# A change to a kernel

A Trainium2 kernel in Tile for eight cores. Each change is traced through the code before it is run; then its result is given, and at the end why.

## The inputs

From the reference program:

~~~python
kernel_name = 'mk_conv_preact_d2_conv_nchw512_ab1c07'
_drawn_inputs = setup_float32
def setup_float32(seed: int = 0):
    np.random.seed(seed)
    _w = jnp.asarray
    def _rec_inputs():
        import jax
        import jax.numpy as jnp
        _gk = jax.random.key(0)
        x = -0.0002928 + 1 * jax.random.normal(jax.random.fold_in(_gk, 1), (8, 512, 32, 32), jnp.float32)
        return x
    x = _rec_inputs()
    def _L0_conv_setup():
        import jax, jax.numpy as jnp
        import numpy as np
        DIM = 512
        NUM_HEADS = 8
        KEY_DIM = 64
        VALUE_DIM = 64
        key = jax.random.key(0)
        k1, k2, k3, k4, k5 = jax.random.split(key, 5)
        s = DIM ** (-0.5)
        x = jax.random.normal(k1, (8, DIM, 32, 32), dtype=jnp.float32)
        query_proj = jax.random.normal(k2, (NUM_HEADS, KEY_DIM, DIM), dtype=jnp.float32) * s
        key_proj = jax.random.normal(k3, (DIM, KEY_DIM), dtype=jnp.float32) * s
        value_proj = jax.random.normal(k4, (DIM, VALUE_DIM), dtype=jnp.float32) * s
        out_proj = jax.random.normal(k5, (DIM, NUM_HEADS, VALUE_DIM), dtype=jnp.float32) * s
        return {'x': x, 'query_proj': query_proj, 'key_proj': key_proj, 'value_proj': value_proj, 'out_proj': out_proj}
    _L0_conv_all = _L0_conv_setup()
    _L0_conv_in = {k: v for k, v in _L0_conv_all.items() if k in ('query_proj', 'key_proj', 'value_proj', 'out_proj', )}
    del _L0_conv_all
    def _L1_conv_setup():
        import jax, jax.numpy as jnp
        import numpy as np
        key = jax.random.key(0)
        k1, k2, k3, k4, k5 = jax.random.split(key, 5)
        B, Cin, H, W = (64, 512, 28, 28)
        Cout, Rout, Rin, KH, KW = (512, 128, 128, 3, 3)
        scale = 0.05
        return {'x': jax.random.normal(k1, (B, Cin, H, W), dtype=jnp.float32), 'first_factor': jax.random.normal(k2, (Rin, Cin), dtype=jnp.float32) * scale, 'core_tensor': jax.random.normal(k3, (Rout, Rin, KH, KW), dtype=jnp.float32) * scale, 'last_factor': jax.random.normal(k4, (Cout, Rout), dtype=jnp.float32) * scale, 'bias': jax.random.normal(k5, (Cout,), dtype=jnp.float32) * scale}
    _L1_conv_all = _L1_conv_setup()
    _L1_conv_in = {k: v for k, v in _L1_conv_all.items() if k in ('first_factor', 'core_tensor', 'last_factor', 'bias', )}
    del _L1_conv_all
    return {
        "x": x,
        "L0_conv_query_proj": _L0_conv_in["query_proj"],
        "L0_conv_key_proj": _L0_conv_in["key_proj"],
        "L0_conv_value_proj": _L0_conv_in["value_proj"],
        "L0_conv_out_proj": _L0_conv_in["out_proj"],
        "L1_conv_first_factor": _L1_conv_in["first_factor"],
        "L1_conv_core_tensor": _L1_conv_in["core_tensor"],
        "L1_conv_last_factor": _L1_conv_in["last_factor"],
        "L1_conv_bias": _L1_conv_in["bias"],
    }
def setup_float32(seed=0):
    import zlib
    import numpy as np
    out = dict(_drawn_inputs(seed))
    spreads = {}
    factors = {}
    for name, (base, spread) in spreads.items():
        noise = np.random.default_rng([zlib.crc32(name.encode()), seed]).standard_normal(out[name].shape)
        drawn = base * np.exp(spread * noise) if base else spread * noise
        out[name] = jnp.asarray(drawn.astype(out[name].dtype))
    for name, factor in factors.items():
        out[name] = (out[name] * factor).astype(out[name].dtype)
    return out
def setup_inputs():
    return {k: jnp.asarray(v).astype(jnp.bfloat16) for k, v in setup_float32(0).items()}
~~~

## The kernel

This version passes the check below.

~~~python
import numpy as np
import ml_dtypes
import concourse.bass as bass
import concourse.tile as tile
from concourse import mybir
from concourse.libnrt import (
    PhysicalAddress,
    get_dma_mask_from_physical,
    logical_to_physical_core_id,
)
F32 = mybir.dt.float32
BF16 = mybir.dt.bfloat16
ACT = mybir.ActivationFunctionType
ALU = mybir.AluOpType
def input_shard_spec():
    return {"x": (("core_a", "core_b", "hbm"), None, None, None)}
def kernel(tc: tile.TileContext, ins: dict, outs: list) -> None:
    nc = tc.nc
    out = outs[0]
    x = ins["x"][0].rearrange("(t p) h w -> p t (h w)", p=128)
    wq = ins["L0_conv_query_proj"].rearrange("h k d -> (h k) d").rearrange("(c p) d -> p c d", p=128)
    wk = ins["L0_conv_key_proj"].rearrange("(t p) k -> p t k", p=128)
    wv = ins["L0_conv_value_proj"].rearrange("(t p) k -> p t k", p=128)
    wo = ins["L0_conv_out_proj"].rearrange("d h v -> d (h v)").rearrange("(t p) e -> p t e", p=128)
    ff = ins["L1_conv_first_factor"]
    core = ins["L1_conv_core_tensor"].rearrange("p q a b -> p q (a b)")
    lf = ins["L1_conv_last_factor"].rearrange("(t p) r -> p t r", p=128)
    bias = ins["L1_conv_bias"].rearrange("(t p) -> p t", p=128)
    ident_np = np.eye(128, dtype=np.float32).astype(ml_dtypes.bfloat16)
    group_np = np.kron(np.eye(8), np.full((16, 16), 1.0 / 16)).astype(np.float32)
    ident_d = nc.inline_tensor(ident_np, name="ident_c")
    group_d = nc.inline_tensor(group_np, name="group_c")
    with (
        tc.tile_pool(name="const", bufs=1) as cp,
        tc.tile_pool(name="pp", bufs=3) as pp,
        tc.tile_pool(name="small", bufs=4) as sp,
        tc.tile_pool(name="psS", bufs=2, space=bass.MemoryType.PSUM) as psS,
        tc.tile_pool(name="psO", bufs=1, space=bass.MemoryType.PSUM) as psO,
        tc.tile_pool(name="psM", bufs=2, space=bass.MemoryType.PSUM) as psM,
    ):
        fixed = tc.manual_schedule(engines={mybir.EngineType.PE})
        fixed.__enter__()
        nc.scalar.preload_act_table_set("natural_log_exp_and_others")
        res = cp.tile([128, 8, 4, 1024], BF16, name="res")
        collective = tc.collective(replica_groups=[list(range(8))], shared_outs=[res[:]], sems=4)
        cc_ = collective.__enter__()
        x_sb = cp.tile([128, 4, 1024], BF16, name="x_sb")
        for t in (0, 2):
            nc.sync.dma_start(out=x_sb[:, t, :], in_=x[:, t, :])
            nc.scalar.dma_start(out=x_sb[:, t + 1, :], in_=x[:, t + 1, :])
        wq_n = cp.tile([128, 4, 512], BF16, name="wq_n")
        nc.sync.dma_start(out=wq_n[:], in_=wq)
        ident = cp.tile([128, 128], BF16, name="ident")
        nc.gpsimd.dma_start(out=ident[:], in_=ident_d[:, :])
        group = cp.tile([128, 128], F32, name="group")
        nc.gpsimd.dma_start(out=group[:], in_=group_d[:, :])
        wkk = cp.tile([128, 4, 128], BF16, name="wkk")
        nc.sync.dma_start(out=wkk[:, :, 0:64], in_=wk)
        wv_n = cp.tile([128, 4, 64], BF16, name="wv_n")
        nc.sync.dma_start(out=wv_n[:], in_=wv)
        wo_n = cp.tile([128, 4, 512], BF16, name="wo_n")
        nc.sync.dma_start(out=wo_n[:], in_=wo)
        ff_n = cp.tile([128, 512], BF16, name="ff_n")
        nc.sync.dma_start(out=ff_n[:], in_=ff[:, :])
        lf_n = cp.tile([128, 4, 128], BF16, name="lf_n")
        nc.sync.dma_start(out=lf_n[:], in_=lf)
        core_n = cp.tile([128, 128, 9], BF16, name="core_n")
        nc.sync.dma_start(out=core_n[:], in_=core)
        bias_b = cp.tile([128, 4], BF16, name="bias_b")
        with nc.allow_non_contiguous_dma(reason="512 bias words"):
            nc.sync.dma_start(out=bias_b[:], in_=bias)
        eps = cp.tile([128, 1], F32, name="eps")
        nc.vector.memset(eps[:], 1e-5)
        shift = cp.tile([128, 1], F32, name="shift")
        nc.vector.memset(shift[:], 0.0)
        v_sb = cp.tile([128, 8, 65], BF16, name="v_sb")
        nc.gpsimd.memset(v_sb[:, :, 64:65], 1.0)
        rpad = cp.tile([128, 34, 34], BF16, name="rpad")
        nc.gpsimd.memset(rpad[:], 0.0)
        nc.gpsimd.tensor_copy(out=wkk[:, :, 64:128], in_=wkk[:, :, 0:64])
        bias_sb = cp.tile([128, 4], F32, name="bias_sb")
        nc.gpsimd.tensor_copy(out=bias_sb[:], in_=bias_b[:])
        def channel_stats(stats, t, src_halves, name):
            bn = sp.tile([128, 2, 6], F32, name="bn_" + name)
            for j in range(2):
                nc.vector.bn_stats(out=bn[:, j, :], in_=src_halves[j])
            mv = sp.tile([128, 2], F32, name="mv_" + name)
            nc.vector.bn_aggr(out=mv[:], in_=bn[:])
            nc.vector.tensor_copy(out=stats[:, t, 0:1], in_=mv[:, 0:1])
            nc.vector.scalar_tensor_tensor(
                out=stats[:, t, 1:2], in0=mv[:, 0:1], scalar=mv[:, 0:1], in1=mv[:, 1:2],
                op0=ALU.mult, op1=ALU.add,
            )
        def channel_stats_act(stats, t, src, name):
            junk = pp.tile([128, 1024], BF16, name="junk_" + name, bufs=1)
            nc.scalar.activation(
                out=junk[:], in_=src, func=ACT.Square, scale=1.0 / 32.0, accum_out=stats[:, t, 1:2]
            )
            junk2 = pp.tile([128, 1024], BF16, name="junk2_" + name, bufs=1)
            nc.scalar.activation(
                out=junk2[:], in_=src, func=ACT.Copy, scale=1.0 / 1024.0, accum_out=stats[:, t, 0:1]
            )
        def group_norm_coeffs(stats, k, name):
            ps = psM.tile([128, k, 2], F32, name="ps_" + name, tag="m")
            nc.tensor.matmul(ps[:], lhsT=group[:], rhs=stats, start=True, stop=True)
            mean = sp.tile([128, k], F32, name="mean_" + name)
            nc.vector.tensor_copy(out=mean[:], in_=ps[:, :, 0])
            var = sp.tile([128, k], F32, name="var_" + name)
            nc.vector.tensor_tensor(out=var[:], in0=mean[:], in1=mean[:], op=ALU.mult)
            nc.vector.tensor_tensor(out=var[:], in0=ps[:, :, 1], in1=var[:], op=ALU.subtract)
            scale = sp.tile([128, k], F32, name="scale_" + name)
            nc.scalar.activation(out=scale[:], in_=var[:], func=ACT.Ln, bias=eps[:])
            nc.scalar.activation(out=scale[:], in_=scale[:], func=ACT.Exp, scale=-0.5)
            return mean, scale
        stats1 = cp.tile([128, 4, 2], F32, name="stats1")
        channel_stats(stats1, 0, [x_sb[:, 0, 0:512], x_sb[:, 0, 512:1024]], "a")
        channel_stats_act(stats1, 1, x_sb[:, 1, :], "a")
        for t in (2, 3):
            channel_stats(stats1, t, [x_sb[:, t, 0:512], x_sb[:, t, 512:1024]], "a")
        wqT = cp.tile([128, 4, 512], BF16, name="wqT")
        pq16 = psS.tile([128, 4, 512], BF16, name="ps")
        for t in range(4):
            for c in range(4):
                nc.tensor.transpose(pq16[:, t, c * 128:(c + 1) * 128], wq_n[:, c, t * 128:(t + 1) * 128], ident[:])
        nc.scalar.copy(out=wqT[:, 0:2, :], in_=pq16[:, 0:2, :])
        nc.scalar.copy(out=wqT[:, 2:4, :], in_=pq16[:, 2:4, :])
        mean1, scale1 = group_norm_coeffs(stats1[:], 4, "a")
        nbias1 = sp.tile([128, 4], F32, name="nbias1")
        nc.vector.scalar_tensor_tensor(
            out=nbias1[:], in0=mean1[:], scalar=-1.0, in1=scale1[:], op0=ALU.mult, op1=ALU.mult
        )
        woT = cp.tile([128, 4, 512], BF16, name="woT")
        ffT = cp.tile([128, 4, 128], BF16, name="ffT")
        lfT = cp.tile([128, 4, 128], BF16, name="lfT")
        coreT = cp.tile([128, 9, 128], BF16, name="coreT")
        po16 = psS.tile([128, 4, 512], BF16, name="ps")
        for c in range(4):
            for t in range(4):
                nc.tensor.transpose(po16[:, c, t * 128:(t + 1) * 128], wo_n[:, t, c * 128:(c + 1) * 128], ident[:])
        nc.scalar.copy(out=woT[:], in_=po16[:])
        xn = cp.tile([128, 4, 1024], BF16, name="xn")
        for t in range(4):
            nc.vector.tensor_scalar(
                out=xn[:, t, 0:512], in0=x_sb[:, t, 0:512], scalar1=mean1[:, t:t + 1], scalar2=scale1[:, t:t + 1],
                op0=ALU.subtract, op1=ALU.mult,
            )
        for t in range(4):
            nc.vector.tensor_scalar(
                out=xn[:, t, 512:1024], in0=x_sb[:, t, 512:1024], scalar1=mean1[:, t:t + 1],
                scalar2=scale1[:, t:t + 1], op0=ALU.subtract, op1=ALU.mult,
            )
        kk = cp.tile([128, 1024], BF16, name="kk")
        q_sb = cp.tile([128, 4, 1024], BF16, name="q_sb")
        def project_k(j):
            pk = psM.tile([128, 512], F32, name="pk", tag="m")
            for t in range(4):
                nc.tensor.matmul(pk[:], lhsT=wkk[:, t, :], rhs=xn[:, t, j * 512:(j + 1) * 512], start=t == 0, stop=t == 3)
                if t < 3:
                    yield
            nc.vector.tensor_copy(out=kk[:, j * 512:(j + 1) * 512], in_=pk[:])
        def project_q_pair(g, u):
            pq = psM.tile([128, 2, 256], F32, name="pq", tag="m")
            for i in range(2):
                for t in range(4):
                    c = 2 * g + i
                    nc.tensor.matmul(
                        pq[:, i, :], lhsT=wqT[:, t, c * 128:(c + 1) * 128], rhs=xn[:, t, u * 256:(u + 1) * 256],
                        start=t == 0, stop=t == 3,
                    )
                    if t % 2 == 1 and (i, t) != (1, 3):
                        yield
            nc.vector.tensor_copy(out=q_sb[:, 2 * g:2 * g + 2, u * 256:(u + 1) * 256], in_=pq[:])
        def project_q(c, j):
            pq = psM.tile([128, 512], F32, name="pqj", tag="m")
            for t in range(4):
                nc.tensor.matmul(
                    pq[:], lhsT=wqT[:, t, c * 128:(c + 1) * 128], rhs=xn[:, t, j * 512:(j + 1) * 512],
                    start=t == 0, stop=t == 3,
                )
                if t < 3:
                    yield
            nc.vector.tensor_copy(out=q_sb[:, c, j * 512:(j + 1) * 512], in_=pq[:])
        def project_v(half):
            pv = psM.tile([128, 4, 64], F32, name="pv", tag="m")
            for i in range(4):
                m = half * 4 + i
                for t in range(4):
                    nc.tensor.matmul(
                        pv[:, i, :], lhsT=xn[:, t, m * 128:(m + 1) * 128], rhs=wv_n[:, t, :],
                        start=t == 0, stop=t == 3,
                    )
                if i < 3:
                    yield
            nc.vector.tensor_copy(out=v_sb[:, half * 4:half * 4 + 4, 0:64], in_=pv[:])
        def run(gen):
            for _ in gen:
                pass
        def conv_weights(part):
            if part == 0:
                pt = psO.tile([128, 9, 128], BF16, name="po")
                for i in range(9):
                    nc.tensor.transpose(pt[:, i, :], core_n[:, :, i], ident[:])
                nc.vector.tensor_copy(out=coreT[:], in_=pt[:])
            else:
                src, dst = (ff_n, ffT) if part == 1 else (lf_n, lfT)
                pt = psM.tile([128, 4, 128], BF16, name="ptw", tag="m")
                for t in range(4):
                    sl = src[:, t * 128:(t + 1) * 128] if part == 1 else src[:, t, :]
                    nc.tensor.transpose(pt[:, t, :], sl, ident[:])
                nc.vector.tensor_copy(out=dst[:], in_=pt[:])
            yield
        x1 = cp.tile([128, 4, 1024], BF16, name="x1")
        xn2 = cp.tile([128, 4, 1024], BF16, name="xn2")
        stats2 = cp.tile([128, 4, 2], F32, name="stats2")
        rpart = cp.tile([128, 1024], F32, name="rpart")
        steps = [(u, g, m) for u in range(4) for g in range(2) for m in range(8)]
        scores = {}
        def emit_scores(s):
            u, g, m = s
            ps = psS.tile([128, 2, 512], F32, name="ps")
            for cc in range(2):
                for e in range(2):
                    nc.tensor.matmul(
                        ps[:, e, cc * 256:(cc + 1) * 256],
                        lhsT=kk[e * 64:(e + 1) * 64, m * 128:(m + 1) * 128],
                        rhs=q_sb[e * 64:(e + 1) * 64, 2 * g + cc, u * 256:(u + 1) * 256], start=True, stop=True,
                    )
            scores[s] = ps
        def transpose_o(o_sb, oT, g):
            pt = psM.tile([128, 512], BF16, name="pto", tag="m")
            for cc in range(2):
                for i in range(2):
                    nc.tensor.transpose(
                        pt[:, (cc * 2 + i) * 128:(cc * 2 + i + 1) * 128],
                        o_sb[:, cc * 2 + i, :, :].rearrange("p e v -> p (e v)"), ident[:]
                    )
            nc.vector.tensor_copy(out=oT[:, 2 * g:2 * g + 2, :].rearrange("p c n -> p (c n)"), in_=pt[:])
            yield
        def project_out(oT, u, par):
            px = psM.tile([128, 512], F32, name="px", tag="m")
            for c in range(4):
                nc.tensor.matmul(px[:], lhsT=oT[:, c, par::2], rhs=woT[:, c, :], start=c == 0, stop=c == 3)
                if c < 3:
                    yield
            cols = slice(par * 512, (par + 1) * 512)
            nc.vector.tensor_tensor(out=x1[:, u, cols], in0=px[:], in1=x_sb[:, u, cols], op=ALU.add)
        def norm2(u):
            channel_stats(stats2, u, [x1[:, u, 0:512], x1[:, u, 512:1024]], "b")
            mean2, scale2 = group_norm_coeffs(stats2[:, u:u + 1, :], 1, "b")
            nc.vector.tensor_scalar(
                out=xn2[:, u, :], in0=x1[:, u, :], scalar1=mean2[:, 0:1], scalar2=scale2[:, 0:1],
                op0=ALU.subtract, op1=ALU.mult,
            )
            yield
        def partial_r(j):
            pr = psM.tile([128, 512], F32, name="prp", tag="m")
            for t in range(3):
                nc.tensor.matmul(pr[:], lhsT=ffT[:, t, :], rhs=xn2[:, t, j * 512:(j + 1) * 512], start=t == 0, stop=t == 2)
                if t < 2:
                    yield
            nc.vector.tensor_copy(out=rpart[:, j * 512:(j + 1) * 512], in_=pr[:])
        queue = []
        def add_extra(gen, ready, deadline):
            queue.append([False, ready, deadline, gen])
        def run_extras(n, budget):
            while queue:
                due = any(item[2] <= n for item in queue)
                if budget <= 0 and not due:
                    return
                open_items = [item for item in queue if item[0]]
                if not open_items:
                    open_items = [item for item in queue if item[1] <= n]
                if not open_items:
                    return
                item = min(open_items, key=lambda it: it[2])
                item[0] = True
                budget -= 1
                if next(item[3], "end") == "end":
                    queue.remove(item)
        run(project_k(0))
        run(project_q_pair(0, 0))
        emit_scores(steps[0])
        emit_scores(steps[1])
        run(project_v(0))
        run(project_k(1))
        add_extra(project_v(1), 0, 2)
        add_extra(project_q_pair(1, 0), 0, 5)
        add_extra(conv_weights(1), 1, 17)
        add_extra(conv_weights(2), 1, 18)
        add_extra(project_q_pair(0, 1), 0, 13)
        add_extra(project_q_pair(1, 1), 0, 21)
        for c in range(4):
            add_extra(project_q(c, 1), 0, 29 if c < 2 else 37)
        run(conv_weights(0))
        oT = po = None
        for n, s in enumerate(steps):
            u, g, m = s
            if m == 0:
                if g == 0:
                    oT = pp.tile([128, 4, 256], BF16, name="oT", bufs=2)
                po = psO.tile([128, 2, 512], F32, name="po")
            p = pp.tile([128, 2, 512], BF16, name="p")
            nc.scalar.activation(out=p[:], in_=scores.pop(s)[:], func=ACT.Exp, bias=shift[:])
            if n + 2 < len(steps):
                emit_scores(steps[n + 2])
            for e in range(2):
                for i in range(4):
                    nc.tensor.matmul(
                        po[:, e, i * 65:(i + 1) * 65], lhsT=p[:, e, i * 128:(i + 1) * 128], rhs=v_sb[:, m, :],
                        start=m == 0 and i == 0, stop=m == 7 and i == 3, skip_group_check=True,
                    )
            if m == 7:
                po4 = po[:, :, 0:260].rearrange("p e (i v) -> p e i v", v=65)
                rec = sp.tile([128, 2, 4], F32, name="rec")
                nc.vector.reciprocal(out=rec[:], in_=po4[:, :, :, 64])
                o_sb = pp.tile([128, 4, 2, 64], BF16, name="o_sb", bufs=2)
                nc.vector.tensor_tensor(
                    out=o_sb[:].rearrange("p i e v -> p e i v"), in0=po4[:, :, :, 0:64],
                    in1=rec[:].unsqueeze(3).to_broadcast([128, 2, 4, 64]), op=ALU.mult,
                )
                add_extra(transpose_o(o_sb, oT, g), n + 2, n + 5)
                if g == 1:
                    add_extra(project_out(oT, u, 0), n + 3, n + 12)
                    add_extra(project_out(oT, u, 1), n + 4, n + 13)
                    add_extra(norm2(u), n + 5, n + 15)
                    if u == 2:
                        add_extra(partial_r(0), n + 12, n + 100)
                        add_extra(partial_r(1), n + 12, n + 101)
            run_extras(n, 1)
        run_extras(1000, 1000)
        assert not queue
        for j in range(2):
            pr = psM.tile([128, 512], F32, name="pr", tag="m")
            nc.tensor.matmul(pr[:], lhsT=ffT[:, 3, :], rhs=xn2[:, 3, j * 512:(j + 1) * 512], start=True, stop=True)
            nc.vector.tensor_tensor(
                out=rpad[:, 1 + 16 * j:17 + 16 * j, 1:33], in0=pr[:].rearrange("p (a b) -> p a b", b=32),
                in1=rpart[:, j * 512:(j + 1) * 512].rearrange("p (a b) -> p a b", b=32), op=ALU.add,
            )
        y_sb = cp.tile([128, 1024], BF16, name="y_sb")
        for j in range(2):
            py = psM.tile([128, 512], F32, name="py", tag="m")
            for a in range(9):
                dy, dx = a // 3, a % 3
                nc.tensor.matmul(
                    py[:], lhsT=coreT[:, a, :], rhs=rpad[:, 16 * j + dy:16 * j + dy + 16, dx:dx + 32],
                    start=a == 0, stop=a == 8,
                )
            nc.scalar.copy(out=y_sb[:, j * 512:(j + 1) * 512], in_=py[:])
        mine = [cp.tile([128, 1024], BF16, name=f"mine{d}") for d in range(4)]
        for d in range(4):
            for j in range(2):
                pz = psM.tile([128, 512], F32, name="pz", tag="m")
                nc.tensor.matmul(
                    pz[:], lhsT=lfT[:, d, :], rhs=y_sb[:, j * 512:(j + 1) * 512], start=True, stop=True
                )
                nc.vector.scalar_tensor_tensor(
                    out=mine[d][:, j * 512:(j + 1) * 512], in0=pz[:], scalar=bias_sb[:, d:d + 1],
                    in1=x1[:, d, j * 512:(j + 1) * 512], op0=ALU.add, op1=ALU.add,
                )
        fixed.__exit__(None, None, None)
        for d in range(4):
            for arm in tc.SwitchCoreId([mybir.EngineType.Pool, mybir.EngineType.SP, mybir.EngineType.Activation], n=256):
                rank = arm.logical % 8
                base = arm.logical - rank
                phys0 = logical_to_physical_core_id(base, arm.node_id_4)
                if rank == 0:
                    if d == 0:
                        cc_.wait_entry_barrier(synchronizes=[res[:]])
                    total = 0
                    for r in range(1, 8):
                        src = logical_to_physical_core_id(base + r, arm.node_id_4)
                        total += bin(get_dma_mask_from_physical(src, phys0)).count("1")
                    nc.sync.dma_start(
                        out=out[0, d * 128:(d + 1) * 128].rearrange("p h w -> p (h w)"), in_=mine[d][:]
                    )
                    cc_.wait_inc(cc_.sems[d], total, acquire=[res[:, :, d, :]])
                    for r in range(1, 8):
                        eng = nc.sync if r % 2 else nc.scalar
                        eng.dma_start(
                            out=out[r, d * 128:(d + 1) * 128].rearrange("p h w -> p (h w)"),
                            in_=res[:, r, d, :],
                        )
                else:
                    pa = PhysicalAddress.from_phys(phys0)
                    cc_.remote_dma(
                        res[:, rank, d, :], mine[d][:], remote_sem=cc_.sems[d], pid=pa.pnc, routing_id=pa.rid,
                        dma_engine_mask=get_dma_mask_from_physical(arm.pa.phys, phys0),
                    )
        collective.__exit__(None, None, None)
~~~

## The check

Each version is built for the chip and then run in the instruction-level simulator with its race detector on. The run must end, and the outputs must be finite and agree with the reference within bounds. A version can fail by a data race, a semaphore race, a deadlock, NaN or inf, wrong values, a read of memory that it has not written, or a refusal by the build. The simulator fills memory that was never written with NaN and refuses most reads of bytes that still belong to an earlier tile. Tile gives a tile its slot at its first write; tiles of one tag take their slots in the order in which the code first writes them, while other ready work may be reordered; a deadlock over slots is found when the kernel is built.

## Change 1, to the kernel above

~~~diff
--- before.py
+++ after.py
@@ -71,8 +71,6 @@
             nc.sync.dma_start(out=bias_b[:], in_=bias)
         eps = cp.tile([128, 1], F32, name="eps")
         nc.vector.memset(eps[:], 1e-5)
-        shift = cp.tile([128, 1], F32, name="shift")
-        nc.vector.memset(shift[:], 0.0)
         v_sb = cp.tile([128, 8, 65], BF16, name="v_sb")
         nc.gpsimd.memset(v_sb[:, :, 64:65], 1.0)
         rpad = cp.tile([128, 34, 34], BF16, name="rpad")
@@ -292,41 +290,72 @@
         for c in range(4):
             add_extra(project_q(c, 1), 0, 29 if c < 2 else 37)
         run(conv_weights(0))
-        oT = po = None
-        for n, s in enumerate(steps):
-            u, g, m = s
-            if m == 0:
-                if g == 0:
-                    oT = pp.tile([128, 4, 256], BF16, name="oT", bufs=2)
-                po = psO.tile([128, 2, 512], F32, name="po")
-            p = pp.tile([128, 2, 512], BF16, name="p")
-            nc.scalar.activation(out=p[:], in_=scores.pop(s)[:], func=ACT.Exp, bias=shift[:])
-            if n + 2 < len(steps):
-                emit_scores(steps[n + 2])
-            for e in range(2):
-                for i in range(4):
+        outputs = {}
+        pending = []
+        def finish_quad(u, g, n):
+            po = outputs.pop((u, g))
+            po4 = po[:, :, 0:260].rearrange("p e (i v) -> p e i v", v=65)
+            rec = sp.tile([128, 2, 4], F32, name="rec")
+            nc.vector.reciprocal(out=rec[:], in_=po4[:, :, :, 64])
+            o_sb = pp.tile([128, 4, 2, 64], BF16, name="o_sb", bufs=2)
+            nc.vector.tensor_tensor(
+                out=o_sb[:].rearrange("p i e v -> p e i v"), in0=po4[:, :, :, 0:64],
+                in1=rec[:].unsqueeze(3).to_broadcast([128, 2, 4, 64]), op=ALU.mult,
+            )
+            if g == 0:
+                outputs[u] = pp.tile([128, 4, 256], BF16, name="oT", bufs=2)
+            oT = outputs[u]
+            add_extra(transpose_o(o_sb, oT, g), n + 1, n + 4)
+            if g == 1:
+                add_extra(project_out(oT, u, 0), n + 2, n + 12)
+                add_extra(project_out(oT, u, 1), n + 2, n + 13)
+                add_extra(norm2(u), n + 5, n + 15)
+                if u == 2:
+                    add_extra(partial_r(0), n + 12, n + 100)
+                    add_extra(partial_r(1), n + 12, n + 101)
+        def accumulate(step, half, p, first, last):
+            u, g, m = step
+            if first:
+                outputs[u, g] = psO.tile([128, 2, 512], F32, name="po")
+            po = outputs[u, g]
+            for i in range(4):
+                for r in range(2):
+                    e = half ^ r
+                    rows = slice(r * 64, (r + 1) * 64)
                     nc.tensor.matmul(
-                        po[:, e, i * 65:(i + 1) * 65], lhsT=p[:, e, i * 128:(i + 1) * 128], rhs=v_sb[:, m, :],
-                        start=m == 0 and i == 0, stop=m == 7 and i == 3, skip_group_check=True,
-                    )
-            if m == 7:
-                po4 = po[:, :, 0:260].rearrange("p e (i v) -> p e i v", v=65)
-                rec = sp.tile([128, 2, 4], F32, name="rec")
-                nc.vector.reciprocal(out=rec[:], in_=po4[:, :, :, 64])
-                o_sb = pp.tile([128, 4, 2, 64], BF16, name="o_sb", bufs=2)
-                nc.vector.tensor_tensor(
-                    out=o_sb[:].rearrange("p i e v -> p e i v"), in0=po4[:, :, :, 0:64],
-                    in1=rec[:].unsqueeze(3).to_broadcast([128, 2, 4, 64]), op=ALU.mult,
-                )
-                add_extra(transpose_o(o_sb, oT, g), n + 2, n + 5)
-                if g == 1:
-                    add_extra(project_out(oT, u, 0), n + 3, n + 12)
-                    add_extra(project_out(oT, u, 1), n + 4, n + 13)
-                    add_extra(norm2(u), n + 5, n + 15)
-                    if u == 2:
-                        add_extra(partial_r(0), n + 12, n + 100)
-                        add_extra(partial_r(1), n + 12, n + 101)
-            run_extras(n, 1)
+                        po[:, e, i * 65:(i + 1) * 65], lhsT=p[rows, e, i * 128:(i + 1) * 128], rhs=v_sb[rows, m, :],
+                        start=first and i == 0, stop=last and i == 3, skip_group_check=True,
+                    )
+        total_units = 16
+        done_units = 0
+        hold = -1
+        n = -1
+        while True:
+            n += 1
+            if n < len(steps):
+                s = steps[n]
+                p = pp.tile([128, 2, 512], BF16, name="p", bufs=5)
+                nc.scalar.activation(out=p[:], in_=scores.pop(s)[:], func=ACT.Exp)
+                pending += [(s, 0, p), (s, 1, p)]
+                if n + 2 < len(steps):
+                    emit_scores(steps[n + 2])
+            if n >= len(steps) and not pending:
+                break
+            for unit in list(pending):
+                step, half, p = unit
+                if half != n % 2 or n <= hold:
+                    continue
+                if any(other[0][:2] != step[:2] for other in pending[:pending.index(unit)]):
+                    continue
+                pending.remove(unit)
+                done_units += 1
+                accumulate(step, half, p, done_units == 1, done_units == total_units)
+                if done_units == total_units:
+                    done_units = 0
+                    hold = n
+                    finish_quad(step[0], step[1], n)
+            if n % 2 == 1:
+                run_extras(n, 2)
         run_extras(1000, 1000)
         assert not queue
         for j in range(2):
~~~

### Trace

1. The hunks in order.
 - Hunk 1 drops `shift` and its memset.
 - Hunk 2a: `finish_quad` takes over the reciprocal, `o_sb`, `oT` and `add_extra` work, with new ready and deadline numbers.
 - Hunk 2b: `accumulate` splits each P·V matmul into two 64-row matmuls. They write `po` (tag "po", two banks, `e` selecting the bank).
 - Hunk 2c: the loop keeps a `pending` list, gives `p` five slots, issues one `half` per trip, and runs `run_extras(n, 2)` on odd n only.

2. Does Exp without `bias=shift[:]` lack an operand? `nc.scalar.activation(out=scale[:], in_=scale[:], func=ACT.Exp, scale=-0.5)` already takes Exp without a bias. The removed bias was 0.0, so the value is unchanged, and no other line reads `shift`. Closed.

3. Does the split cover the contraction? Half 0 gives r=0→e=0 on rows 0–63 and r=1→e=1 on rows 64–127. Half 1 gives r=0→e=1 and r=1→e=0. Over both halves each `e` gets both row blocks. The operands `p[rows,...]` and `v_sb[rows, m, :]` start at the same partition, 0 or 64, both legal tile positions. The ones column is summed by halves too, so the denominator is complete.

4. The loop by hand.
 - n=0: (0,0), one unit done.
 - n=1: (0,1),(1,1). n=2: (1,0),(2,0). Two per trip through n=7 makes 15.
 - n=8: (7,0) is the sixteenth; `hold = 8` keeps (8,0) back in that trip.
 - n=9: (8,1),(9,1) open the next group. n=10: (8,0),(9,0),(10,0). n=15 reaches 15, and n=16 finishes with (15,0).
 - The groups finish at 8, 16, …, 64. At n=64 pending holds (63,0); n=65 breaks. The count of 16 is exact and no unit mixes groups.

5. Start flags: on the first unit, i=0 starts both r, hence both banks, even when that unit has half 1 (n=9). A start clears bits for the whole bank over all four quadrants, since M is 128. Columns i=1..3 then find clear bits and overwrite; later units add. No second start falls inside a group. Closed.

6. Are extras still emitted before their readers, with odd trips only?
 - `project_v(1)` takes four calls: two at n=1, two at n=3. `v_sb[:, 4]` is first read at n=4 by (4,0).
 - `project_q_pair(1,0)`: deadline 5, forced to its end at n=5; steps[8] is emitted at n=6.
 - Deadlines 13, 21, 29 and 37 are all odd and force completion one trip before the scores emitted at 14, 22, 30 and 38.
 
 All close.

7. Output extras.
 - The first transpose (ready 9, deadline 12) runs at n=11, behind the open `project_q_pair(0,1)`. The g=1 one runs at 17.
 - `project_out(oT,0,0)` runs at 23–25, the other at 29, `norm2(0)` at 31.
 - For u=2: transposes at 43 and 49, projections at 51–57, `norm2(2)` at 61, `partial_r(0)` opened at 63.
 - The drain finishes it, then takes u=3 in deadline order, 68, 76, 77, 79, and then `partial_r(1)`.
 
 Each reader follows its writer.

8. Slots. `p` of step 8 is last read at n=10, and with five slots it is reused at n=13. `oT` of u=2 is first written at 43, after u=0's last projection at 29. `o_sb` with two slots is transposed before the second following quad. Only one generator is open at a time, so tag "m" with two slots holds one open tile. The next `po` write waits for `finish_quad`'s vector reads, which do not wait on it. No cycle appears. SBUF growth is two more 2 KiB slots less the 32-byte slot of `shift`, small against well over 20 KiB left.

9. Bank use by row tiles. Rows 0–63 and 64–127 are different row tiles, and the Trainium skill's PSUM page says two TensorE writes from different row tiles of one tiling mode into one bank × quadrant at once raise a collision. Inside one unit, r=0 writes bank `half` and r=1 the other bank; units of one half repeat that mapping. So inside a trip there is no shared bank.

10. Between trips the mapping flips: after half 0, row tile 1 owned bank 1; then row tile 0 writes bank 1. What separates them? Normally `emit_scores(steps[n + 2])` stands first in the next trip. Its four 256-column matmuls use row tile e=0, e=1, e=0, e=1. The e=1 ones must follow the old row-tile-1 matmul on the same rows, and starts are in program order, so the new row-tile-0 matmul comes after the old write. The middle trips, such as 9→10, are covered.

11. The last trips lack that separator: `if n + 2 < len(steps)` holds only to n=61.
 - 61→62: `run_extras(61, 2)` issues the `norm2(2)` full-row matmul. Separated.
 - 62→63: n=62 is even, so `if n % 2 == 1` skips the extras; n=63 emits no scores; no group ends at 62.
 - 63→64: `partial_r(0)` issues full-row matmuls at 63. Separated.

12. The 62→63 pair exactly. n=62 issues (61,0),(62,0); the last matmul is i=3, r=1, e=1: rows 64–127 into bank 1. n=63 issues (62,1) first: i=0, r=0, e=1: rows 0–63 into bank 1. They are adjacent in the PE order fixed by `manual_schedule`. The second needs `p` of step 62, already read by (62,0), so no Exp wait falls between.

13. Does queue order protect this pair? The TensorE page says matmuls in distinct row groups run concurrently with starts about 4 ns apart; program order of start and end does not prevent overlap. Both have 65 columns over all four quadrants, so they write the same bank × quadrants while overlapping. Their columns differ, 195–259 against 0–64, but the collision is by bank. Same-engine queue order adds no semaphore here. The suspicion stands.

14. Weighing: arithmetic, flags, extras and slots close. The one open fault is the unsplit 62→63 junction, two row tiles writing bank 1 of `po` back to back. On the chip it is a collision; the remaining doubt is whether the simulator models the overlap at this single junction. The forecast is a PSUM bank conflict, with a pass as the alternative.

Verdict before the run: it fails with a data race (chance of passing: 42 in 100).

### Result

The version failed with a data race.

~~~text
concourse.bass_interp.WorkerRaceCondition: Worker process crashed during simulation: 1 (exit code 1), 2 (exit code 1), 3 (exit code 1), 4 (exit code 1), 5 (exit code 1), 6 (exit code 1), 7 (exit code 1), 8 (exit code 1)
Worker 1 raised bass_rust.PsumBankConflict: PSUM bank conflict (core 0): PE WRITE(po_316) and the earlier PE WRITE(po_316) both use PSUM bank 5, partitions 0-31, and nothing orders them: the earlier instruction is PE instruction #187 and engine PE is only synchronized with PE instructions through #163. PSUM collision: two Tensor Engine matmuls from different row tiles (stationary operands at SBUF partitions 64 and 0, tiling mode 64x128) write the same PSUM bank quadrant (partitions 0-127 and 0-127) without ordering. The PE array runs different row tiles of one tiling mode concurrently; on trn2 [cut]
Prior Instruction I-324 :  PE Matmult out=[dt.float32@po_316_set+707:[[1024, 128], [1, 65]]] in=[dt.bfloat16@v_sb_146_set+33280:[[520, 64], [1, 65]], dt.bfloat16@p_309_set+66432:[[1024, 64], [1, 128]]] start_tensor_calc=False stop_tensor_calc=False tile_size=(64, 128) tile_position=(64, 0) ldweights=False  layer=timed_kernel
Current Instruction I-332 :  PE Matmult out=[dt.float32@po_316_set+512:[[1024, 128], [1, 65]]] in=[dt.bfloat16@v_sb_146_set:[[520, 64], [1, 65]], dt.bfloat16@p_309_set+512:[[1024, 64], [1, 128]]] start_tensor_calc=False stop_tensor_calc=False tile_size=(64, 128) tile_position=(0, 0) ldweights=False  layer=timed_kernel
Prior Instruction Traceback:
File "kernel.py", line 352, in kernel
accumulate(step, half, p, done_units == 1, done_units == total_units)
File "kernel.py", line 325, in accumulate
nc.tensor.matmul(
~~~

## Trying a fix

Prior I-324 and current I-332 both read p_309 and write po_316. `+707` is 512 + 195, so bank 1, i=3; rows 64-127, block m=0: unit (0,0), r=1, at n=0. `+512` is bank 1, i=0, from rows 0-63: unit (0,1), r=0, at n=1. `e = half ^ r` swapped the banks. Step 10 wrongly lets `emit_scores` separate them: its 64-row matmuls share the 64x128 mode. So every flip is exposed, not only 62→63. The message is cut after "on trn2"; likely only a mode change orders row tiles. A repair must separate each unit from the last. Four accumulators would need two more banks, and none is free. Making each unit's i=0 product full-row, for `e = half`, separates every unit without extra products.

~~~diff
--- before.py
+++ after.py
@@ -319,5 +319,9 @@
                 outputs[u, g] = psO.tile([128, 2, 512], F32, name="po")
             po = outputs[u, g]
-            for i in range(4):
+            nc.tensor.matmul(
+                po[:, half, 0:65], lhsT=p[:, half, 0:128], rhs=v_sb[:, m, :],
+                start=first, stop=False, skip_group_check=True,
+            )
+            for i in range(1, 4):
                 for r in range(2):
                     e = half ^ r
@@ -325,5 +329,5 @@
                     nc.tensor.matmul(
                         po[:, e, i * 65:(i + 1) * 65], lhsT=p[rows, e, i * 128:(i + 1) * 128], rhs=v_sb[rows, m, :],
-                        start=first and i == 0, stop=last and i == 3, skip_group_check=True,
+                        start=first and i == 1 and r == 1, stop=last and i == 3, skip_group_check=True,
                     )
         total_units = 16
~~~

Each unit now opens with a 128-row matmul, so a mode change stands at every flip. The two units of a step supply i=0 for both banks once. The full matmul starts bank `half`; i=1, r=1 starts the other, once each per group; its later i=0 write finds clear bits and overwrites. No space is added. The main risk is that the detector does not take a mode change as ordering, since #163 may instead rest on the `coreT` copy's wait. Chance of passing: 77 in 100.

The patched version failed with a data race.

~~~text
concourse.bass_interp.WorkerRaceCondition: Worker process crashed during simulation: 1 (exit code 1), 2 (exit code 1), 3 (exit code 1), 4 (exit code 1), 5 (exit code 1), 6 (exit code 1), 7 (exit code 1), 8 (exit code 1)
Worker 1 raised bass_rust.PsumBankConflict: PSUM bank conflict (core 0): PE WRITE(po_316) and the earlier PE WRITE(po_316) both use PSUM bank 5, partitions 0-31, and nothing orders them: the earlier instruction is PE instruction #185 and engine PE is only synchronized with PE instructions through #163. PSUM collision: two Tensor Engine matmuls from different row tiles (stationary operands at SBUF partitions 64 and 0, tiling mode 64x128) write the same PSUM bank quadrant (partitions 0-127 and 0-127) without ordering. The PE array runs different row tiles of one tiling mode concurrently; on trn2 [cut]
[cut]
~~~

### A second try, on top of the first

The first try found the right pair; its patch fell short. A unit now has 1 + 6 matmuls, 14 PE instructions with weight loads, so #172-#185 are n=0's unit and #185 its last, r=1 into bank 1. The current matmul, rows 0-63 in the same mode, likely the i=1 one at n=1, follows the full-row matmul, yet PE stays synchronized through #163, the last `core_n` transpose, which the `coreT` copy waited for. So a mode change orders nothing here. Both tracebacks are cut. `e = half ^ r` can stop choosing the bank: row tile r then owns bank r. All its partial sums need 8 * 65 = 520 of 512 columns, so i=3 stays full-row, at column 390 of bank e; six tiled blocks take 390, in all 455. `finish_quad` then adds the banks.

~~~diff
--- before.py
+++ after.py
@@ -295,5 +295,14 @@
         def finish_quad(u, g, n):
             po = outputs.pop((u, g))
-            po4 = po[:, :, 0:260].rearrange("p e (i v) -> p e i v", v=65)
+            acc = pp.tile([128, 2, 4, 65], F32, name="acc", bufs=2)
+            nc.vector.tensor_copy(
+                out=acc[:, :, 0:3, :], in_=po[:, 0, 0:390].rearrange("p (e i v) -> p e i v", e=2, v=65)
+            )
+            nc.vector.tensor_tensor(
+                out=acc[:, :, 0:3, :], in0=po[:, 1, 0:390].rearrange("p (e i v) -> p e i v", e=2, v=65),
+                in1=acc[:, :, 0:3, :], op=ALU.add,
+            )
+            nc.vector.tensor_copy(out=acc[:, :, 3, :], in_=po[:, :, 390:455])
+            po4 = acc[:]
             rec = sp.tile([128, 2, 4], F32, name="rec")
             nc.vector.reciprocal(out=rec[:], in_=po4[:, :, :, 64])
@@ -320,14 +329,15 @@
             po = outputs[u, g]
             nc.tensor.matmul(
-                po[:, half, 0:65], lhsT=p[:, half, 0:128], rhs=v_sb[:, m, :],
+                po[:, half, 390:455], lhsT=p[:, half, 384:512], rhs=v_sb[:, m, :],
                 start=first, stop=False, skip_group_check=True,
             )
-            for i in range(1, 4):
+            for i in range(3):
                 for r in range(2):
                     e = half ^ r
                     rows = slice(r * 64, (r + 1) * 64)
                     nc.tensor.matmul(
-                        po[:, e, i * 65:(i + 1) * 65], lhsT=p[rows, e, i * 128:(i + 1) * 128], rhs=v_sb[rows, m, :],
-                        start=first and i == 1 and r == 1, stop=last and i == 3, skip_group_check=True,
+                        po[:, r, (e * 3 + i) * 65:(e * 3 + i + 1) * 65],
+                        lhsT=p[rows, e, i * 128:(i + 1) * 128], rhs=v_sb[rows, m, :],
+                        start=first and i == 0 and r != half, stop=last and i == 2, skip_group_check=True,
                     )
         total_units = 16
~~~

No bank of `po` now sees two row tiles of the 64x128 mode. Full-row and tiled writes still share banks, but the last run passed such pairs before it stopped. Each bank gets one start: the full matmul in bank `half`, i=0 in the other. Each vector instruction reads `po` through one input only. `acc` adds 2 x 2080 bytes, well within the space. Left are the four-dimensional views and a slip that the race hid. Chance of passing: 85 in 100.

The patched version passed the check.

The run confirms that binding row tile r to bank r cures the reported race; it was not run on a chip. The patch gives up row tiling for i=3, a quarter of P·V, and adds vector work in `finish_quad`. Try 1's "every flip is exposed" is too wide: at 8→9 `po` waits for `finish_quad`'s reads. Its "A repair must separate each unit from the last" is too strict: the patch that passed separates no units and only stops the row tiles from swapping banks. Its "likely only a mode change orders row tiles" guessed at left-out text, and the next run refuted it for the checker; "likely the i=1 one" is also inferred.

## Why change 1 failed

The rule comes from the PSUM page of the Trainium skill and from the message: different row tiles of one tiling mode must not write one bank quadrant unordered. Queue order is not enough for that, and the first try's run shows that a full-row matmul between the two writes is not enough for the checker either.

Before the change each P·V matmul used all 128 rows, so `po` never saw two row tiles. The score matmuls are row-tiled, but there row tile e always writes bank e of its own `ps`.

On a chip the named pair is unclear, since four score matmuls intervene. The bare flip at 62→63 would collide by the PSUM page (not run).

The trace in hindsight. The forecast was right. Steps 9 and 10 found the mechanism, the bank mapping flipping between row tiles, but the pair reported is 0→1, not 62→63. For the checker, step 10's "The middle trips, such as 9→10, are covered" is false as an argument from scores: 0→1 had the same scores between and was refused. Step 11's "The last trips lack that separator" treats scores as a separator, and its "Separated" rests on full-row matmuls alone, which the first try's run refused as ordering. Step 14's "The one open fault is the unsplit 62→63 junction" is false: 0→1 comes first, and 2→3 likely has the same form. The result settles the doubt whether the checker reports such an unordered pair; 62→63 itself was not reached. The patched version no longer depends on any separator between the two 64-row tiles inside a group.

To carry over. When a contraction is split into 64-row matmuls, list for each PSUM bank quadrant which row tile writes it last and first across every change of half. Do not count other matmuls in between, row-tiled or full-row, as ordering for the checker: keep each bank quadrant to one row tile of a tiling mode, or have a wait that covers the earlier matmul, or an explicit drain, between them.
